# A change to a kernel

A Trainium2 kernel in Tile. Each change is traced through the code before it is run; then its result is given, and at the end why.

## The inputs

From the reference program:

~~~python
kernel_name = 'mk_gnn_resnorm_d2_gnn_r8_920a73'
~~~

The reference program's inputs, by name, type and shape:

~~~text
x: float32 [6250, 160]
src: int32 [200000]
dst: int32 [200000]
edge_attr_10: float32 [200000, 10]
edge_attr_4: float32 [200000, 4]
node_vec1: float32 [6250, 1]
L0_gnn_W1: float32 [64, 64]
L0_gnn_W2: float32 [32, 64]
L0_gnn_W3: float32 [64, 32]
L0_gnn_W4: float32 [32, 32]
L0_gnn_W5: float32 [32, 32]
L0_gnn_Ws: float32 [64, 64]
L0_gnn_Wv: float32 [32, 32]
L1_gnn_W_si0: float32 [64, 64]
L1_gnn_W_si1: float32 [32, 32]
L1_gnn_W_l1_0: float32 [64, 64]
L1_gnn_W_l1_1: float32 [32, 32]
L1_gnn_W_l2_00: float32 [64, 64]
L1_gnn_W_l2_10: float32 [32, 64]
L1_gnn_W_l2_01: float32 [64, 32]
L1_gnn_W_l2_11: float32 [32, 32]
L1_gnn_W_fc1: float32 [10, 100]
L1_gnn_W_fc2: float32 [100, 192]
~~~

## The kernel

This version passes the check below. Parts that the changes do not touch are left out, as marked.

~~~python
import math
from contextlib import ExitStack
import concourse.bass as bass
import concourse.tile as tile
from concourse import bass_isa, mybir
from concourse.bass import ds
from concourse.masks import make_identity
from concourse._compat import with_exitstack
F32 = mybir.dt.float32
BF16 = mybir.dt.bfloat16
I32 = mybir.dt.int32
AF = mybir.ActivationFunctionType
ALU = mybir.AluOpType
AX = mybir.AxisListType
PSUM = bass.MemoryType.PSUM
P = 128
N = 6250
E = 200000
D = 160
M0, M1 = 64, 32
J = 4
CH = P * J
NCH = -(-E // CH)
NB = -(-N // P)
EPS = 1e-5
UNROLL = 4
C0 = 1.0 / math.sqrt(M0 + M1)
C1 = math.sqrt(3.0 / (M0 + 2 * M1))
INV3 = 1.0 / math.sqrt(3.0)
INV6 = 1.0 / math.sqrt(6.0)
LIN_S = 1.0 / math.sqrt(M0)
# ... lines 32 to 44 stand in the diff
               w00, w10, w01, w11, wfc1, wfc2, out):
    nc = tc.nc
    weights = (w1t, w2t, w3t, w4t, w5t, ws, wv, wsi0, wsi1, wl10, wl11, w00, w10, w01, w11, wfc1, wfc2)
# ... lines 48 to 112 stand in the diff
    const = ctx.enter_context(tc.tile_pool(name="const", bufs=1))
    dram = ctx.enter_context(tc.tile_pool(name="dram", bufs=1, space=bass.MemoryType.DRAM))
# ... lines 115 to 120 stand in the diff
    nc.vector.memset(zero, 0.0)
    a_sb = const.tile([P, NB], F32, name="a_sb")
    wb = const.tile([P, 5, D], F32, name="wb")
    wn = const.tile([P, 2 * D], F32, name="wn")
    wn2 = const.tile([M1, 2 * D], F32, name="wn2")
    wc = const.tile([P, 5, D], F32, name="wc")
    fc1 = const.tile([P, 100], F32, name="fc1")
    fc2 = const.tile([100, 192], F32, name="fc2")
    def clear(k):
        nc.scalar.activation(acc[:, k, :], zero[:, 0:1].to_broadcast([P, NW]), AF.Copy)
    def prepare(wp, wpp):
        nc.sync.dma_start(a_sb, avec)
        for w in (wb, wn, wn2, wc):
# ... lines 134 to 142 stand in the diff
        nc.sync.dma_start(wvs, wv)
        def product(name, wt, right, scale):
            k, m = wt.shape
            n = right.shape[1]
            ts = wp.tile([k, m], F32, name=name + "_t")
            nc.sync.dma_start(ts, wt)
            pp = wpp.tile([P, D], F32, name="ph")[:m, :n]
            nc.tensor.matmul(pp, ts, right, start=True, stop=True)
            r = wp.tile([m, n], F32, name=name + "_s")
            nc.scalar.activation(r, pp, AF.Copy, scale=scale)
            return r
        p1 = product("p1", w1t, wss, C0 * LIN_S)
        p2 = product("p2", w2t, wss, C0 * INV3 * LIN_S)
        p3 = product("p3", w3t, wvs, C1 * INV3 * LIN_V)
# ... lines 157 to 163 stand in the diff
        for half in range(2):
            put(0, half, half, p1, None)
            for i in range(3):
                put(i + 1, half, half, p3, i)
        for i in range(3):
            put(0, 2 + i, 0, p4, i)
            put(i + 1, 2 + i, 0, p2, None)
            put((i + 2) % 3 + 1, 2 + (i + 1) % 3, 0, p5, i)
            put((i + 1) % 3 + 1, 2 + (i + 2) % 3, 0, p5, i, -1.0)
        for o, (w_0, w_1) in enumerate(((wl10, wl11), (wsi0, wsi1))):
            nc.sync.dma_start(wn[0:M0, o * D:o * D + M0], w_0)
            for i in range(2):
                nc.sync.dma_start(wn[M0 + M1 * i:M0 + M1 * (i + 1),
                                     o * D + M0 + M1 * i:o * D + M0 + M1 * (i + 1)], w_1)
            nc.sync.dma_start(wn2[:, o * D + 128:o * D + 160], w_1)
# ... lines 179 to 207 stand in the diff
            s.enter_context(tc.manual_schedule())
# ... lines 209 to 223 stand in the diff
                    attributes(c // 32 + 1)
            def attributes(b):
                n = min(32, NCH - 32 * b)
                if n <= 0:
                    return
                raw = RAW[b] = hp.tile([P, 512], F32, name="raw", bufs=1)
                if n < 32:
                    nc.vector.memset(raw, 0.0)
                for q in range(4):
                    nc.sync.dma_start(raw[32 * q:32 * q + n, :],
                                      sh[32 * b:32 * b + n, 32 * q:32 * q + 32, :].rearrange("c p f -> c (p f)"))
            def turn(b):
                if b in RAW:
                    SH[b] = hp.tile([P, 16, 32], F32, name="sh")
                    nc.vector.transpose(SH[b], RAW.pop(b).rearrange("r (p f) -> r f p", f=16))
            def onehot(c):
                if c == 0:
# ... lines 241 to 261 stand in the diff
                h = H.pop(c)
                for q in range(0, J, 2):
                    pw = pp.tile([P, 2, 192], F32, name="pw")
# ... lines 265 to 322 stand in the diff
            def projected(name, pool, weights, b):
                r = rows(b)
                po = T[name, b] = pool.tile([P, D], F32, name=name)
                for g in range(5):
                    lhs = acc[:, g, b * P:b * P + r]
                    nc.tensor.matmul(po[:r], lhs, weights[:, g, :], start=(g == 0), stop=(g == 4))
            def deviation(b):
                r = rows(b)
                sd = T["sd", b] = np_.tile([P, 1], F32, name="sd")
                nc.scalar.activation(sd[:r], T["mv", b][:r, 1:2], AF.Sqrt, bias=eps[:r])
            def moments(b, z):
                r = rows(b)
                stats = np_.tile([P, 6], F32, name="stats")
                nc.vector.bn_stats(stats[:r], z[:r])
                mv = T["mv", b] = np_.tile([P, 2], F32, name="mv")
                nc.vector.bn_aggr(mv[:r], stats[:r])
            def normed(name, b):
                r = rows(b)
                rs = np_.tile([P, 1], F32, name="rs")
                nc.vector.reciprocal(rs[:r], T.pop(("sd", b))[:r])
# ... lines 343 to 351 stand in the diff
                r = rows(b)
                rl = T["rl", b] = np_.tile([P, D], F32, name="rl")
                nc.scalar.activation(rl[:r], T.pop(("ph", b))[:r], AF.Relu)
                nc.scalar.activation(acc[:, :, b * P:b * P + r], zero[:, :, None].to_broadcast([P, 5, r]), AF.Copy)
            def residual(b):
                r = rows(b)
                z = T["z", b] = np_.tile([P, D], F32, name="z")
                nc.vector.scalar_tensor_tensor(z[:r], T.pop(("xt", b))[:r], 2.0, T.pop(("rl", b))[:r],
                                               op0=ALU.mult, op1=ALU.add)
                moments(b, z)
            def turned(b):
                r = rows(b)
                x1 = T["x1", b]
                xp = T["xp", b] = pn.tile([P, 2, P], F32, name="xp")
                nc.tensor.transpose(xp[:, 0, :r], x1[:r, 0:P], ident[:r, :r])
                nc.tensor.transpose(xp[:M1, 1, :r], x1[:r, P:D], ident[:r, :r])
            def kept(b):
                r = rows(b)
                xp = T.pop(("xp", b))
                xT = T["xT", b] = np_.tile([P, 2, P], F32, name="xT")
                nc.scalar.activation(xT[:, 0, :r], xp[:, 0, :r], AF.Copy)
                nc.scalar.activation(xT[:M1, 1, :r], xp[:M1, 1, :r], AF.Copy)
            def linear(b):
                r = rows(b)
                xT = T.pop(("xT", b))
                pl = T["pl", b] = pn.tile([P, 2 * D], F32, name="pl")
                nc.tensor.matmul(pl[:r], xT[:, 0, :r], wn, start=True, stop=False)
                nc.tensor.matmul(pl[:r], xT[:M1, 1, :r], wn2, start=False, stop=True)
            def written(b):
                r = rows(b)
                pl = T.pop(("pl", b))
                y = np_.tile([P, D], F32, name="y")
                nc.scalar.activation(y[:r], pl[:r, 0:D], AF.Copy, scale=a_sb[:r, b:b + 1])
                nc.scalar.dma_start(ytab[b * P:b * P + r, :], y[:r])
                base = np_.tile([P, D], F32, name="base")
                nc.vector.scalar_tensor_tensor(base[:r], pl[:r, D:2 * D], a_sb[:r, b:b + 1], T.pop(("x1", b))[:r],
# ... lines 388 to 395 stand in the diff
                for g in range(5):
                    lhs = acc[:, g, b * P:b * P + r]
                    nc.tensor.matmul(po[:r], lhs, wc[:, g, :], start=(g == 0), stop=(g == 4))
            def residual_last(b):
                r = rows(b)
                z = T["z", b] = np_.tile([P, D], F32, name="z")
                nc.vector.scalar_tensor_tensor(z[:r], T.pop(("po", b))[:r], a_sb[:r, b:b + 1],
                                               T.pop(("base", b))[:r], op0=ALU.mult, op1=ALU.add)
                moments(b, z)
            def sent(b):
# ... lines 406 to 421 stand in the diff
                            f(b)
                if not layer and t < 5:
# ... lines 424 to 433 stand in the diff
            w00, w10, w01, w11, wfc1, wfc2, out):
    nc = tc.nc
    const = ctx.enter_context(tc.tile_pool(name="any_const", bufs=1))
    dram = ctx.enter_context(tc.tile_pool(name="any_dram", bufs=1, space=bass.MemoryType.DRAM))
    ytab = dram.tile([N, D], F32, name="ytab")
    dsts = rel.bitcast(I32)
    nc.sync.dma_start(dsts, dst)
    a_sb = const.tile([P, NB], F32, name="a_sb")
    nc.sync.dma_start(a_sb, avec)
    ident = const.tile([P, P], F32, name="ident")
    make_identity(nc, ident)
    iota = const.tile([P, P], F32, name="iota")
    nc.gpsimd.iota(iota, pattern=[[1, P]], base=0, channel_multiplier=0,
                   allow_small_or_imprecise_dtypes=True)
    blk = const.tile([P, NB], F32, name="blk")
    nc.gpsimd.iota(blk, pattern=[[P, NB]], base=0, channel_multiplier=0,
                   allow_small_or_imprecise_dtypes=True)
    zl = const.tile([P, P], BF16, name="zl")
    nc.vector.memset(zl, 0.0)
    zr = const.tile([P, 512], BF16, name="zr")
    nc.vector.memset(zr, 0.0)
    eps = const.tile([P, 1], F32, name="eps")
    nc.vector.memset(eps, EPS)
    bnd = const.tile([1, 2, NB], I32, name="bnd")
    with tc.tile_pool(name="any_rng", bufs=1) as rp, tc.tile_pool(name="any_rngp", bufs=1, space=PSUM) as rpp:
        dstf = rp.tile([P, NCH, J], F32, name="dstf")
        nc.vector.tensor_copy(dstf, dsts)
        mm = rp.tile([P, 2, NCH], F32, name="mm")
        nc.vector.tensor_reduce(mm[:, 0, :], dstf, AX.X, ALU.max)
        nc.vector.tensor_reduce(mm[:, 1, :], dstf, AX.X, ALU.min)
        nc.vector.tensor_scalar(mm[:, 1, :], mm[:, 1, :], -1.0, None, op0=ALU.mult)
        mx = rp.tile([P, 2, NCH], F32, name="mx")
        nc.gpsimd.partition_all_reduce(mx.rearrange("p a c -> p (a c)"), mm.rearrange("p a c -> p (a c)"),
                                       P, bass_isa.ReduceOp.max)
        ends = rp.tile([P, 2], F32, name="ends")
        nc.gpsimd.iota(ends[:, 0:1], pattern=[[0, 1]], base=0, channel_multiplier=P,
                       allow_small_or_imprecise_dtypes=True)
        nc.vector.tensor_scalar(ends[:, 1:2], ends[:, 0:1], -1.0, float(-P), op0=ALU.mult, op1=ALU.add)
        cs = rp.tile([P, 2, NCH], F32, name="cs")
        nc.gpsimd.iota(cs[:, 0, :], pattern=[[1, NCH]], base=1, channel_multiplier=0,
                       allow_small_or_imprecise_dtypes=True)
        nc.vector.tensor_scalar(cs[:, 1, :], cs[:, 0, :], -1.0, float(NCH + 1), op0=ALU.mult, op1=ALU.add)
        t = rp.tile([P, NCH], F32, name="t")
        nc.vector.tensor_scalar(t, mx[:, 1, :], ends[:, 1:2], None, op0=ALU.is_gt)
        touch = rp.tile([P, NCH], F32, name="touch")
        nc.vector.scalar_tensor_tensor(touch, mx[:, 0, :], ends[:, 0:1], t, op0=ALU.is_ge, op1=ALU.mult)
        nc.vector.tensor_mul(cs, cs, touch[:, None, :].to_broadcast([P, 2, NCH]))
        far = rp.tile([P, 2], F32, name="far")
        nc.vector.tensor_reduce(far, cs, AX.X, ALU.max)
        st = rp.tile([P, 2], F32, name="st")
        nc.vector.tensor_scalar(st[:, 0:1], far[:, 1:2], -1.0, float(NCH), op0=ALU.mult, op1=ALU.add)
        nc.vector.tensor_sub(st[:, 1:2], far[:, 0:1], st[:, 0:1])
        nc.vector.tensor_scalar(st[:, 1:2], st[:, 1:2], 0.0, None, op0=ALU.max)
        nc.vector.tensor_scalar(st[:, 0:1], st[:, 0:1], float(NCH - 1), None, op0=ALU.min)
        for i in range(2):
            pt = rpp.tile([1, P], F32, name="pt")
            nc.tensor.transpose(pt, st[:, i:i + 1], ident)
            nc.vector.tensor_copy(bnd[:, i, :], pt[:, :NB])
    wb = const.tile([P, 5, D], F32, name="wb")
    nc.vector.memset(wb, 0.0)
    wn = const.tile([P, 2 * D], F32, name="wn")
    nc.vector.memset(wn, 0.0)
    wn2 = const.tile([M1, 2 * D], F32, name="wn2")
    nc.vector.memset(wn2, 0.0)
    wc = const.tile([P, 4, D], F32, name="wc")
    nc.vector.memset(wc, 0.0)
    fc1 = const.tile([10, 100], F32, name="fc1")
    nc.scalar.dma_start(fc1, wfc1)
    fc2 = const.tile([100, 192], F32, name="fc2")
    nc.scalar.dma_start(fc2, wfc2)
    with tc.tile_pool(name="any_wp", bufs=1) as wp, tc.tile_pool(name="any_wpp", bufs=2, space=PSUM) as wpp:
        wss = wp.tile([M0, M0], F32, name="wss")
        nc.sync.dma_start(wss, ws)
        wvs = wp.tile([M1, M1], F32, name="wvs")
        nc.sync.dma_start(wvs, wv)
        def product(name, wt, right, scale):
            k, m = wt.shape
            n = right.shape[1]
            ts = wp.tile([k, m], F32, name=name + "_t")
# ... lines 513 to 515 left out
            r = wp.tile([m, n], F32, name=name + "_s")
            nc.scalar.activation(r, pp, AF.Copy, scale=scale)
            return r
        p1 = product("p1", w1t, wss, C0 * LIN_S)
        p2 = product("p2", w2t, wss, C0 * INV3 * LIN_S)
        p3 = product("p3", w3t, wvs, C1 * INV3 * LIN_V)
        p4 = product("p4", w4t, wvs, C1 * INV3 * LIN_V)
        p5 = product("p5", w5t, wvs, C1 * INV6 * LIN_V)
        def put(k, block, half, w, vec, sign=1.0):
            g, r = divmod(5 * k + block, 4)
            cols = slice(0, M0) if vec is None else slice(M0 + M1 * vec, M0 + M1 * (vec + 1))
            nc.vector.tensor_scalar(wb[32 * r:32 * r + 32, g, cols], w[32 * half:32 * half + 32, :],
                                    sign, None, op0=ALU.mult)
# ... lines 529 to 537 left out
        for o, (w_0, w_1) in enumerate(((wl10, wl11), (wsi0, wsi1))):
            nc.sync.dma_start(wn[0:M0, o * D:o * D + M0], w_0)
            for i in range(2):
                nc.sync.dma_start(wn[M0 + M1 * i:M0 + M1 * (i + 1),
                                     o * D + M0 + M1 * i:o * D + M0 + M1 * (i + 1)], w_1)
            nc.sync.dma_start(wn2[:, o * D + 128:o * D + 160], w_1)
        nc.vector.tensor_scalar(wn[0:M0, :], wn[0:M0, :], LIN_S, None, op0=ALU.mult)
        nc.vector.tensor_scalar(wn[M0:P, :], wn[M0:P, :], LIN_V, None, op0=ALU.mult)
        nc.vector.tensor_scalar(wn2, wn2, LIN_V, None, op0=ALU.mult)
        def place(block, half, w, vec):
            g, r = divmod(block, 4)
            cols = slice(0, M0) if vec is None else slice(M0 + M1 * vec, M0 + M1 * (vec + 1))
            nc.scalar.dma_start(wc[32 * r:32 * r + 32, g, cols], w[32 * half:32 * half + 32, :])
        for half in range(2):
            place(half, half, w00, None)
            for i, blocks in enumerate(((6, 7), (8, 10), (11, 12))):
                place(blocks[half], half, w01, i)
        for i, block in enumerate((5, 9, 13)):
            place(2 + i, 0, w11, i)
            place(block, 0, w10, None)
        for g in range(4):
            rows = P if g < 3 else M0
            nc.vector.tensor_scalar(wc[:rows, g, :], wc[:rows, g, :], L2_SCALE, None, op0=ALU.mult)
        for block in (5, 9, 13):
            g, r = divmod(block, 4)
            v = wc[32 * r:32 * r + 32, g, :]
            nc.vector.tensor_scalar(v, v, INV3, None, op0=ALU.mult)
    base = const.tile([P, NB, D], F32, name="base")
    def sums(layer, table, acc):
        width = acc.shape[2]
        banks = -(-width // 512)
        with ExitStack() as s:
            pipe_pool = s.enter_context(tc.tile_pool(name=f"any_pipe{layer}", bufs=1))
            work = s.enter_context(tc.tile_pool(name=f"any_work{layer}", bufs=3))
            ps_acc = s.enter_context(tc.tile_pool(name=f"any_psa{layer}", bufs=1, space=PSUM))
            ps_w = s.enter_context(tc.tile_pool(name=f"any_psw{layer}", bufs=2, space=PSUM)) if layer else None
            with tc.For_i(0, NB, 1) as b:
                lo = nc.values_load(bnd[0:1, 0, ds(b, 1)], min_val=0, max_val=NCH - 1,
                                    skip_runtime_bounds_check_because="clamped on chip")
                n = nc.values_load(bnd[0:1, 1, ds(b, 1)], min_val=0, max_val=NCH,
                                   skip_runtime_bounds_check_because="counts chunks")
                ids = work.tile([P, P], F32, name="ids", bufs=1)
                first = work.tile([P, 1], F32, name="first", bufs=1)
                nc.vector.tensor_copy(first, blk[:, ds(b, 1)])
                nc.vector.tensor_scalar(ids, iota, first, None, op0=ALU.add)
                ps = ps_acc.tile([P, banks, 512], F32, name="ps")
                for k in range(banks):
                    nc.tensor.matmul(ps[:, k, :], zl, zr, start=True, stop=False, skip_group_check=True)
                def chunk(i):
                    return nc.s_assert_within(lo + i, 0, NCH - 1,
                                              skip_runtime_bounds_check_because="lo + n is at most NCH")
                def load(pipe, i):
                    c = chunk(i)
                    idx = pipe.intermediate_tile([P, J], I32, name="idx")
                    nc.gpsimd.tensor_copy(idx, srcs[:, ds(c, 1), :].rearrange("p a j -> p (a j)"))
                    g = [pipe.intermediate_tile([P, D], F32, name=f"g{j}") for j in range(J)]
                    for j in range(J):
                        nc.gpsimd.indirect_dma_start(
                            out=g[j], out_offset=None, in_=table,
                            in_offset=bass.IndirectOffsetOnAxis(ap=idx[:, j:j + 1], axis=0))
                    s4 = pipe.intermediate_tile([P, J, 4], F32, name="s4")
                    nc.sync.dma_start(s4.rearrange("p j k -> p (j k)"),
                                      sh[ds(c, 1), :, :].rearrange("c p f -> p (c f)"))
                    r = (idx, s4, *g)
                    if layer:
                        et = pipe.intermediate_tile([10, CH], F32, name="et")
                        nc.sync.dma_start(et, ea[:, ds(c * CH, CH)])
                        r = (et,) + r
                    return r
                def compute(pipe, i, r):
                    c = chunk(i)
                    if layer:
                        et, *r = r
                    idx, s4, *g = r
                    df = work.tile([P, J], F32, name="df")
                    nc.vector.tensor_copy(df, dsts[:, ds(c, 1), :].rearrange("p a j -> p (a j)"))
                    if layer:
                        ph = ps_w.tile([100, CH], F32, name="ph")
                        nc.tensor.matmul(ph, fc1, et, start=True, stop=True)
                        h = work.tile([100, CH], F32, name="h", bufs=2)
                        nc.scalar.activation(h, ph, AF.Relu, scale=FC_SCALE)
                        hv = h.rearrange("f (p j) -> f j p", j=J)
                    for j in range(J):
                        oh = work.tile([P, P], F32, name="oh")
                        nc.vector.tensor_scalar(oh, ids, df[:, j:j + 1], None, op0=ALU.is_equal)
                        os = work.tile([P, 4, P], F32, name="os")
                        nc.vector.tensor_scalar(os[:, 0, :], ids, df[:, j:j + 1], s4[:, j, 0:1],
                                                op0=ALU.is_equal, op1=ALU.mult)
                        for k in range(1, 4):
                            nc.scalar.activation(os[:, k, :], oh, AF.Copy, scale=s4[:, j, k:k + 1])
                        if layer:
                            pw = ps_w.tile([P, 192], F32, name="pw")
                            nc.tensor.matmul(pw, hv[:, j, :], fc2, start=True, stop=True)
                            m = messages(pw, g[j], work)
                            parts = [m[:, 0:160],
# ... lines 633 to 636 left out
                        else:
                            parts = [g[j]] * 4
                            outs = [ps[:, k // 2, (k % 2) * D:(k % 2) * D + D] for k in range(4)]
                        for k in range(4):
                            nc.tensor.matmul(outs[k], os[:, k, :], parts[k], start=False, stop=False,
                                             skip_group_check=True)
                tc.For_i_pipelined([load, compute], 0, n, pool=pipe_pool, unroll=UNROLL)
                if layer:
                    half = width // 2
# ... lines 646 to 650 left out
    def messages(pw, y, work):
        m = work.tile([P, 384], F32, name="m")
        blocks = m[:, 160:384].rearrange("p (a f) -> p a f", f=32)
        y1 = y[:, M0:].rearrange("p (d u) -> p d u", d=3)
# ... lines 655 to 671 left out
    with tc.tile_pool(name="any_acc0p", bufs=1) as ap0:
        acc = ap0.tile([P, NB, 4 * D], F32, name="acc0")
        sums(0, x, acc)
        with tc.tile_pool(name="any_n0", bufs=3) as np_, tc.tile_pool(name="any_n0t", bufs=1, space=PSUM) as pt, \
                tc.tile_pool(name="any_n0m", bufs=2, space=PSUM) as pm:
            for b in range(NB):
                r = min(P, N - b * P)
                xt = np_.tile([P, D], F32, name="xt")
# ... lines 680 to 683 left out
                at = np_.tile([P, 5, P], F32, name="at")
                nc.vector.tensor_copy(at[:, 0:2, :], tp[:, 0:2, :])
                nc.scalar.activation(at[:, 2:5, :], tp[:, 2:5, :], AF.Copy)
                ph = pm.tile([P, D], F32, name="ph")
# ... lines 688 to 695 left out
                xp = pt.tile([P, 2, P], F32, name="xp")
# ... lines 697 to 709 left out
    with tc.tile_pool(name="any_acc1p", bufs=1) as ap1:
        acc = ap1.tile([P, NB, 448], F32, name="acc1")
        sums(1, ytab, acc)
        with tc.tile_pool(name="any_n1", bufs=3) as np_, tc.tile_pool(name="any_n1t", bufs=2, space=PSUM) as pt, \
                tc.tile_pool(name="any_n1m", bufs=2, space=PSUM) as pm:
            for b in range(NB):
                r = min(P, N - b * P)
                tp = pt.tile([P, 4, P], F32, name="tp")
                at = np_.tile([P, 4, P], F32, name="at")
# ... lines 719 to 724 left out
                po = pm.tile([P, D], F32, name="po")
# ... lines 726 to 734 left out
def kernel(**inputs):
# ... lines 736 to 739 left out
    ep = NCH * CH
    def by_component(v):
        return np.concatenate([v[:, :M0], v[:, M0:].reshape(N, M1, 3).transpose(0, 2, 1).reshape(N, 3 * M1)], 1)
    def padded(v, rows, value=0):
        return np.concatenate([v, np.full((rows - v.shape[0],) + v.shape[1:], value, v.dtype)], 0)
    def ends(v, value):
# ... lines 746 to 771 left out
~~~

## The check

Each version is built for the chip and then run in the instruction-level simulator with its race detector on. The run must end, and the outputs must be finite and agree with the reference within bounds. A version can fail by a data race, a semaphore race, a deadlock, NaN or inf, wrong values, a read of memory that it has not written, or a refusal by the build. The simulator fills memory that was never written with NaN and refuses most reads of bytes that still belong to an earlier tile. Tile gives a tile its slot at its first write; tiles of one tag take their slots in the order in which the code first writes them, while other ready work may be reordered; a deadlock over slots is found when the kernel is built.

## Change 1, to the kernel above

~~~diff
--- before.py
+++ after.py
@@ -32,13 +32,20 @@
 LIN_V = 1.0 / math.sqrt(M1)
 FC_SCALE = math.sqrt(2.0) / math.sqrt(10.0) / math.sqrt(100.0)
 L2_SCALE = 0.5 / math.sqrt(M0 + M1) / math.sqrt(16.0)
-W = 40
+W = 32
 NW = N + W + 2
+HALF = 312
+NWIN = HALF + 2 * (NCH - HALF)
+WIDTHS = ((3, 32), (128, 16), (208, 24), (HALF, 32), (NCH, 24))
 GRING = 8
 PREPARE = 8
 def closing(b):
     f = math.sqrt(min(1.0, P * (b + 1) / N))
     return min(NCH - 1, math.ceil((E * f + 5.0 * math.sqrt(E * f * (1.0 - f))) / CH) - 1)
+def windows(c):
+    return (c,) if c < HALF else (HALF + 2 * (c - HALF), HALF + 2 * (c - HALF) + 1)
+def width(c):
+    return next(w for end, w in WIDTHS if c < end)
 @with_exitstack
 def gnn_kernel(ctx: ExitStack, tc: tile.TileContext, x, src, dst, ea, sh, avec,
                w1t, w2t, w3t, w4t, w5t, ws, wv, wsi0, wsi1, wl10, wl11,
@@ -48,65 +55,78 @@
     keep = ctx.enter_context(tc.tile_pool(name="keep", bufs=1))
     rel = keep.tile([P, NCH, J], F32, name="rel")
     srcs = keep.tile([P, NCH, J], I32, name="srcs")
-    low = keep.tile([1, NCH + 1], I32, name="low")
+    low = keep.tile([1, NWIN + 1], I32, name="low")
     fits = keep.tile([1, 1], I32, name="fits")
     ident = keep.tile([P, P], F32, name="ident")
     iota = keep.tile([P, W], F32, name="iota")
-    early = ctx.enter_context(tc.tile_pool(name="early", bufs=2))
+    early = keep.tile([P, 2, J, D], F32, name="early")
     ahead = {}
     with tc.manual_schedule(), tc.tile_pool(name="ends", bufs=1) as ep:
         dsts = ep.tile([P, NCH, J], I32, name="dsts")
-        closed = ep.tile([1, NCH], F32, name="closed")
+        closed = ep.tile([1, NWIN], F32, name="closed")
+        wide = ep.tile([1, NWIN], F32, name="wide")
+        def fill(row, chunk, end, value):
+            if chunk < end:
+                nc.vector.memset(row[:, windows(chunk)[0]:windows(end - 1)[-1] + 1], float(value))
         ends = [-1] + [closing(b) for b in range(NB)]
         for b in range(NB):
-            if ends[b] < ends[b + 1]:
-                nc.vector.memset(closed[:, ends[b] + 1:ends[b + 1] + 1], float(P * b))
+            fill(closed, ends[b] + 1, ends[b + 1] + 1, P * b)
+        for (end, w), begin in zip(WIDTHS, (0,) + tuple(e for e, _ in WIDTHS)):
+            fill(wide, begin, end, w)
         nc.scalar.dma_start(srcs, src)
         nc.sync.dma_start(dsts, dst)
         nc.gpsimd.iota(iota, pattern=[[1, W]], base=0, channel_multiplier=0,
                        allow_small_or_imprecise_dtypes=True)
         make_identity(nc, ident)
-        ahead[0] = gathered(nc, early, srcs, x, 0)
+        ahead[0] = gathered(nc, early[:, 0], srcs, x, 0)
         nc.vector.tensor_copy(rel, dsts)
-        mm = ep.tile([P, 2, NCH], F32, name="mm")
-        nc.vector.tensor_reduce(mm[:, 0, :], rel, AX.X, ALU.max)
-        nc.vector.tensor_reduce(mm[:, 1, :], rel, AX.X, ALU.min)
-        nc.vector.tensor_scalar(mm[:, 1, :], mm[:, 1, :], -1.0, None, op0=ALU.mult)
-        mx = ep.tile([P, 2, NCH], F32, name="mx")
+        mm = ep.tile([P, 2, NWIN], F32, name="mm")
+        halves = [(slice(64 * h, 64 * h + 64), slice(HALF + h, NWIN, 2), slice(HALF, NCH)) for h in range(2)]
+        parts = [(slice(0, P), slice(0, HALF), slice(0, HALF))] + halves
+        nc.vector.memset(mm[:, :, HALF:NWIN], -2.0 * N)
+        for rows, wins, chunks in parts:
+            nc.vector.tensor_reduce(mm[rows, 0, wins], rel[rows, chunks, :], AX.X, ALU.max)
+            nc.vector.tensor_reduce(mm[rows, 1, wins], rel[rows, chunks, :], AX.X, ALU.min)
+            nc.vector.tensor_scalar(mm[rows, 1, wins], mm[rows, 1, wins], -1.0, None, op0=ALU.mult)
+        mx = ep.tile([P, 2, NWIN], F32, name="mx")
         nc.gpsimd.partition_all_reduce(mx.rearrange("p a c -> p (a c)"), mm.rearrange("p a c -> p (a c)"),
                                        P, bass_isa.ReduceOp.max)
-        ahead[1] = gathered(nc, early, srcs, x, 1)
+        ahead[1] = gathered(nc, early[:, 1], srcs, x, 1)
         nc.vector.memset(low, 0)
-        lowf = ep.tile([1, NCH], F32, name="lowf")
+        lowf = ep.tile([1, NWIN], F32, name="lowf")
         nc.vector.tensor_scalar(lowf, mx[0:1, 1, :], -1.0, 0.0, op0=ALU.mult, op1=ALU.max)
-        nc.vector.tensor_scalar(low[:, 0:NCH], lowf, float(N), None, op0=ALU.min)
+        nc.vector.tensor_scalar(low[:, 0:NWIN], lowf, float(N), None, op0=ALU.min)
         far = ep.tile([1, 4], F32, name="far")
-        span = ep.tile([1, NCH], F32, name="span")
+        span = ep.tile([1, NWIN], F32, name="span")
         nc.vector.tensor_add(span, mx[0:1, 0, :], mx[0:1, 1, :])
+        nc.vector.tensor_sub(span, span, wide)
         nc.vector.tensor_reduce(far[:, 0:1], span, AX.X, ALU.max)
         nc.vector.tensor_reduce(far[:, 1:3], mx[0:1, :, :], AX.X, ALU.max)
         nc.vector.tensor_add(closed, closed, mx[0:1, 1, :])
         nc.vector.tensor_reduce(far[:, 3:4], closed, AX.X, ALU.max)
         lim = ep.tile([1, 4], F32, name="lim")
-        for i, v in enumerate((W, N + 1, 1, 1)):
+        for i, v in enumerate((0, N + 1, 1, 1)):
             nc.vector.memset(lim[:, i:i + 1], float(v))
         nc.vector.tensor_tensor(far, far, lim, op=ALU.is_lt)
         nc.vector.tensor_reduce(fits, far, AX.X, ALU.min)
-        nc.vector.tensor_tensor(rel, rel, mx[:, 1, :, None].to_broadcast([P, NCH, J]), op=ALU.add)
+        for rows, wins, chunks in parts:
+            n = chunks.stop - chunks.start
+            nc.vector.tensor_tensor(rel[rows, chunks, :], rel[rows, chunks, :],
+                                    mx[rows, 1, wins][:, :, None].to_broadcast([rows.stop - rows.start, n, J]),
+                                    op=ALU.add)
     go = nc.values_load(fits[0:1, 0:1], min_val=0, max_val=1,
                         skip_runtime_bounds_check_because="a comparison's result")
     with tc.If(go > 0) as both:
-        windowed(tc, x, srcs, rel, low, ident, iota, ahead, ea, sh, avec, *weights, out)
+        windowed(tc, x, srcs, rel, low, ident, iota, early, ahead, ea, sh, avec, *weights, out)
     with both.Else():
         general(tc, x, srcs, rel, dst, ea, sh, avec, *weights, out)
-def gathered(nc, pool, srcs, table, c):
-    g = pool.tile([P, J, D], F32, name="g")
+def gathered(nc, g, srcs, table, c):
     for j in range(J):
         nc.gpsimd.indirect_dma_start(out=g[:, j, :], out_offset=None, in_=table,
                                      in_offset=bass.IndirectOffsetOnAxis(ap=srcs[:, c, j:j + 1], axis=0))
     return g
 @with_exitstack
-def windowed(ctx: ExitStack, tc: tile.TileContext, x, srcs, rel, low, ident, iota, ahead, ea, sh, avec,
+def windowed(ctx: ExitStack, tc: tile.TileContext, x, srcs, rel, low, ident, iota, early, ahead, ea, sh, avec,
              w1t, w2t, w3t, w4t, w5t, ws, wv, wsi0, wsi1, wl10, wl11,
              w00, w10, w01, w11, wfc1, wfc2, out):
     nc = tc.nc
@@ -115,6 +135,7 @@
     ytab = dram.tile([N, D], F32, name="ytab")
     btab = dram.tile([N, D], F32, name="btab")
     acc = const.tile([P, 5, NW], F32, name="acc")
+    ring = const.tile([P, 3, J, 4, W], F32, name="S")
     eps = const.tile([P, 1], F32, name="eps")
     nc.vector.memset(eps, EPS)
     zero = const.tile([P, 5], F32, name="zero")
@@ -134,9 +155,7 @@
             nc.vector.memset(w, 0.0)
         for r in range(2):
             nc.sync.dma_start(fc1[64 * r:64 * r + 10, :], wfc1)
-        for i, f in enumerate((64, 0)):
-            nc.sync.dma_start(fc2[:, 64 * i:64 * i + 64], wfc2[:, f:f + 64])
-        nc.sync.dma_start(fc2[:, 128:192], wfc2[:, 128:192])
+        nc.sync.dma_start(fc2, wfc2)
         wss = wp.tile([M0, M0], F32, name="wss")
         nc.sync.dma_start(wss, ws)
         wvs = wp.tile([M1, M1], F32, name="wvs")
@@ -157,7 +176,7 @@
         p4 = product("p4", w4t, wvs, C1 * INV3 * LIN_V)
         p5 = product("p5", w5t, wvs, C1 * INV6 * LIN_V)
         def put(k, block, half, w, vec, sign=1.0):
-            g, r = (k, block) if block < 4 else (4, k)
+            g, r = block, k
             cols = slice(0, M0) if vec is None else slice(M0 + M1 * vec, M0 + M1 * (vec + 1))
             nc.vector.tensor_scalar(wb[32 * r:32 * r + 32, g, cols], w[32 * half:32 * half + 32, :],
                                     sign, None, op0=ALU.mult)
@@ -179,29 +198,28 @@
         nc.vector.tensor_scalar(wn[0:M0, :], wn[0:M0, :], LIN_S, None, op0=ALU.mult)
         nc.vector.tensor_scalar(wn[M0:P, :], wn[M0:P, :], LIN_V, None, op0=ALU.mult)
         nc.vector.tensor_scalar(wn2, wn2, LIN_V, None, op0=ALU.mult)
-        vec = [slice(M0 + M1 * i, M0 + M1 * (i + 1)) for i in range(3)]
-        nc.sync.dma_start(wc[32:96, 3, 0:M0], w00)
-        for i, (r, g) in enumerate(((96, 3), (64, 4), (96, 4))):
-            nc.sync.dma_start(wc[r:r + 32, g, vec[i]], w11)
         for i in range(3):
-            nc.sync.dma_start(wc[0:M0, i, vec[i]], w01)
-        thirds = ((64, 0), (96, 1), (0, 4))
-        for r, g in thirds:
-            nc.sync.dma_start(wc[r:r + 32, g, 0:M0], w10)
+            v = slice(M0 + M1 * i, M0 + M1 * (i + 1))
+            nc.sync.dma_start(wc[0:32, 2 + i, v], w11)
+            for f in range(2):
+                nc.sync.dma_start(wc[32 * i + 32:32 * i + 64, f, v], w01[32 * f:32 * f + 32, :])
+            nc.sync.dma_start(wc[32 * i + 32:32 * i + 64, 2 + i, 0:M0], w10)
+        for f in range(2):
+            nc.sync.dma_start(wc[0:32, f, 0:M0], w00[32 * f:32 * f + 32, :])
         nc.vector.tensor_scalar(wc, wc, L2_SCALE, None, op0=ALU.mult)
-        for r, g in thirds:
-            nc.vector.tensor_scalar(wc[r:r + 32, g, 0:M0], wc[r:r + 32, g, 0:M0], INV3, None, op0=ALU.mult)
-    def sums(layer, table, gp, hp, sp):
+        for i in range(3):
+            w = wc[32 * i + 32:32 * i + 64, 2 + i, 0:M0]
+            nc.vector.tensor_scalar(w, w, INV3, None, op0=ALU.mult)
+    def sums(layer, table, gp, hp):
         with ExitStack() as s:
             wp = s.enter_context(tc.tile_pool(name=f"w{layer}", bufs=2))
             np_ = s.enter_context(tc.tile_pool(name=f"n{layer}", bufs=2))
-            po = s.enter_context(tc.tile_pool(name=f"po{layer}", bufs=1, space=PSUM))
             if not layer:
                 pn = s.enter_context(tc.tile_pool(name="pn", bufs=1, space=PSUM))
                 up = s.enter_context(tc.tile_pool(name="up", bufs=1))
-            pa = s.enter_context(tc.tile_pool(name=f"pa{layer}", bufs=2 if layer else 4, space=PSUM))
+            pa = s.enter_context(tc.tile_pool(name=f"pa{layer}", bufs=3 if layer else 5, space=PSUM))
             if layer:
-                xp = s.enter_context(tc.tile_pool(name="xp", bufs=2))
+                xp = s.enter_context(tc.tile_pool(name="xp", bufs=1))
                 ph_ = s.enter_context(tc.tile_pool(name="ph", bufs=1, space=PSUM))
                 pp = s.enter_context(tc.tile_pool(name="pp", bufs=2, space=PSUM))
                 pl_ = s.enter_context(tc.tile_pool(name="pl", bufs=1, space=PSUM))
@@ -209,15 +227,23 @@
             G, S, SH, ET, H, M, PA, AT, RAW = {}, {}, {}, {}, {}, {}, {}, {}, {}
             def load(c):
                 if layer or c not in ahead:
-                    G[c] = gathered(nc, gp, srcs, table, c)
+                    G[c] = gathered(nc, gp.tile([P, J, D], F32, name="g"), srcs, table, c)
                 else:
                     G[c] = ahead.pop(c)
-                if c % 2 == 0 and layer:
-                    n = min(2, NCH - c)
-                    et = ET[c // 2] = xp.tile([P, 2, CH // 2], F32, name="et")
-                    part = ea[:, c * CH:(c + n) * CH].rearrange("f (c h e) -> f c h e", c=n, h=2)
-                    for r in range(2):
-                        nc.sync.dma_start(et[64 * r:64 * r + 10, :n, :], part[:, :, r, :])
+                if c % 4 == 0 and layer:
+                    if c % 8:
+                        et = xp.tile([P, 2, CH], F32, name="et")
+                    else:
+                        et = early.rearrange("p a j d -> p (a j d)")
+                        et = et[:, :2 * CH].rearrange("p (s e) -> p s e", s=2)
+                    ET[c // 4] = et
+                    for i in range(2):
+                        if c + 4 <= NCH:
+                            nc.sync.dma_start(et[64 * i:64 * i + 10, :, :],
+                                              ea[:, c * CH:(c + 4) * CH].rearrange("f (s i e) -> f s i e", s=2, i=2)[:, :, i, :])
+                        else:
+                            for k in range(c + i, NCH, 2):
+                                nc.sync.dma_start(et[64 * i:64 * i + 10, (k - c) // 2, :], ea[:, k * CH:(k + 1) * CH])
                 if c == 0:
                     attributes(0)
                 if c % 32 == 12:
@@ -241,21 +267,23 @@
                     turn(0)
                 if c % 32 == 20:
                     turn(c // 32 + 1)
-                oh = po.tile([P, J, W], F32, name="oh")
-                nc.vector.tensor_tensor(oh, iota[:, None, :].to_broadcast([P, J, W]),
-                                        rel[:, c, :, None].to_broadcast([P, J, W]), op=ALU.is_equal)
-                S[c] = sp.tile([P, J, 4, W], F32, name="S")
+                w = width(c)
+                oh = hp.tile([P, J, W], F32, name="oh", bufs=1)
+                nc.vector.tensor_tensor(oh[:, :, :w], iota[:, None, :w].to_broadcast([P, J, w]),
+                                        rel[:, c, :, None].to_broadcast([P, J, w]), op=ALU.is_equal)
+                S[c] = ring[:, c % 3]
                 attr = SH[c // 32][:, :, c % 32].rearrange("p (j k) -> p j k", j=J)
-                nc.vector.tensor_tensor(S[c], oh[:, :, None, :].to_broadcast([P, J, 4, W]),
-                                        attr[:, :, :, None].to_broadcast([P, J, 4, W]), op=ALU.mult)
+                nc.vector.tensor_tensor(S[c][:, :, :, :w], oh[:, :, None, :w].to_broadcast([P, J, 4, w]),
+                                        attr[:, :, :, None].to_broadcast([P, J, 4, w]), op=ALU.mult)
             def hidden(c):
-                ph = ph_.tile([100, 2, CH], F32, name="ph")
-                for r in range(2):
-                    nc.tensor.matmul(ph[:, r, 0:CH // 2], fc1[64 * r:64 * r + 10, :],
-                                     ET[c // 2][64 * r:64 * r + 10, c % 2, :], start=True, stop=True)
+                if c % 2 == 0:
+                    ph = H["p"] = ph_.tile([100, 2, CH], F32, name="ph")
+                    for i in range(min(2, NCH - c)):
+                        g = 64 * i
+                        nc.tensor.matmul(ph[:, i, :], fc1[g:g + 10, :], ET[c // 4][g:g + 10, c % 4 // 2, :],
+                                         start=True, stop=True)
                 H[c] = wp.tile([100, J, P], F32, name="h")
-                nc.scalar.activation(H[c].rearrange("f j (r p) -> f j r p", r=2),
-                                     ph[:, :, 0:CH // 2].rearrange("f r (p j) -> f j r p", j=J),
+                nc.scalar.activation(H[c], H["p"][:, c % 2, :].rearrange("f (p j) -> f j p", j=J),
                                      AF.Relu, scale=FC_SCALE)
             def message(c):
                 m = M[c] = wp.tile([P, J, 320], F32, name="m")
@@ -265,58 +293,42 @@
                     for j in range(2):
                         nc.tensor.matmul(pw[:, j, :], h[:, q + j, :], fc2, start=True, stop=True)
                     y = G[c][:, q:q + 2, :]
-                    mq = m[:, q:q + 2, :]
+                    mq = m[:, q:q + 2, :].rearrange("p j (a u) -> p j a u", a=2)
                     nc.vector.tensor_tensor(
-                        mq.rearrange("p j (a u) -> p j a u", a=2)[:, :, :, 0:64],
-                        pw[:, :, 0:128].rearrange("p j (a u) -> p j a u", a=2),
+                        mq[:, :, :, 0:64], pw[:, :, 0:128].rearrange("p j (a u) -> p j a u", a=2),
                         y[:, :, None, 0:64].to_broadcast([P, 2, 2, 64]), op=ALU.mult)
                     y1 = y[:, :, 64:160].rearrange("p j (d u) -> p j d u", d=3)
-                    for f, w in ((224, 128), (64, 160)):
+                    for a, w in ((0, 128), (1, 160)):
                         nc.vector.tensor_tensor(
-                            mq[:, :, f:f + 96].rearrange("p j (d u) -> p j d u", d=3), y1,
+                            mq[:, :, a, 64:160].rearrange("p j (d u) -> p j d u", d=3), y1,
                             pw[:, :, None, w:w + 32].to_broadcast([P, 2, 3, 32]), op=ALU.mult)
-            def repeat(c):
-                M[c] = wp.tile([P, J, P], F32, name="r", bufs=3)
-                nc.scalar.activation(M[c].rearrange("p j (k f) -> p j k f", k=4),
-                                     G[c][:, :, None, 128:160].to_broadcast([P, J, 4, 32]), AF.Copy)
             def matmuls(c):
                 one = S.pop(c)
-                if layer:
-                    t = M.pop(c)
-                    ab = PA[c] = pa.tile([P, 5, W], F32, name="ab")
-                    parts = [(ab[:, 0:3, :], slice(0, 128), slice(1, 4)),
-                             (ab[:, 3:5, :], slice(128, 256), slice(0, 4, 3)),
-                             (ab[64:128, 4, :], slice(256, 320), slice(0, 1))]
-                    for o, f, k in parts:
-                        for j in range(J):
-                            nc.tensor.matmul(o, t[:, j, f], one[:, j, k, :], start=(j == 0), stop=(j == J - 1),
-                                             skip_group_check=True)
-                else:
-                    t, r = G[c], M.pop(c)
-                    ab = PA[c] = pa.tile([P, 8, W], F32, name="ab")
-                    for j in range(J):
-                        nc.tensor.matmul(ab[:, 0:4, :], t[:, j, 0:128], one[:, j, :, :],
+                t = M.pop(c) if layer else G[c]
+                n = t.shape[2]
+                h = P // len(windows(c))
+                PA[c] = [pa.tile([P, n], F32, name="ab") for w in windows(c)]
+                for j in range(J):
+                    for i, ab in enumerate(PA[c]):
+                        nc.tensor.matmul(ab, one[h * i:h * i + h, j, :, :], t[h * i:h * i + h, j, :],
                                          start=(j == 0), stop=(j == J - 1), skip_group_check=True)
-                    for j in range(J):
-                        nc.tensor.matmul(ab[:, 4:8, :], r[:, j, :], one[:, j, :, :], start=(j == 0), stop=(j == J - 1), skip_group_check=True)
                 del G[c]
             def add(c):
-                if c % 8 == 0:
-                    n = min(8, NCH - c)
-                    _, AT[c // 8] = nc.values_load_multi_w_load_instructions(
-                        low[0:1, c:c + n], engines=[mybir.EngineType.DVE], min_val=0, max_val=N,
-                        skip_runtime_bounds_check_because="clamped on chip")
-                at = AT[c // 8][c % 8]
-                ab = PA.pop(c)
-                def into(rows, g, part):
-                    v = acc[rows, g, ds(at, W)]
-                    nc.vector.tensor_tensor(v, v, part, op=ALU.add)
-                if layer:
-                    into(slice(0, 128), slice(0, 5), ab)
-                else:
-                    into(slice(0, 128), slice(0, 4), ab[:, 0:4, :])
-                    for k in range(4):
-                        into(slice(32 * k, 32 * k + 32), 4, ab[32 * k:32 * k + 32, 4 + k, :])
+                for w, ab in zip(windows(c), PA.pop(c)):
+                    if w % 8 == 0:
+                        n = min(8, NWIN - w)
+                        _, AT[w // 8] = nc.values_load_multi_w_load_instructions(
+                            low[0:1, w:w + n], engines=[mybir.EngineType.DVE], min_val=0, max_val=N,
+                            skip_runtime_bounds_check_because="clamped on chip")
+                    tr = np_.tile([P, 5, W], F32, name="tr", bufs=1)
+                    blocks = ab.rearrange("p (l b f) -> p l b f", b=5, f=32)
+                    if layer:
+                        nc.vector.transpose(tr, blocks[:, 1])
+                        nc.vector.transpose(tr[0:32], blocks[0:32, 0])
+                    else:
+                        nc.vector.transpose(tr, blocks[:, 0])
+                    v = acc[:, :, ds(AT[w // 8][w % 8], width(c))]
+                    nc.vector.tensor_tensor(v, v, tr[:, :, :width(c)], op=ALU.add)
             T = {}
             def rows(b):
                 return min(P, N - b * P)
@@ -343,9 +355,18 @@
                 o = T[name, b] = T.pop(("z", b))
                 nc.vector.tensor_scalar(o[:r], o[:r], T.pop(("mv", b))[:r, 0:1], rs[:r],
                                         op0=ALU.subtract, op1=ALU.mult)
+            def rows_of(name, table, b):
+                k = 2 if layer else 4
+                if b % k == 0:
+                    n = min(k, N // P - b)
+                    some = T[name + "s", b // k] = np_.tile([P, k, D], F32, name=name)
+                    if n > 0:
+                        nc.sync.dma_start(some[:, :n, :], table[b * P:(b + n) * P, :].rearrange("(t p) d -> p t d", p=P))
+                    else:
+                        nc.sync.dma_start(some[:rows(b), 0, :], table[b * P:b * P + rows(b), :])
+                T[name, b] = T[name + "s", b // k][:, b % k, :]
             def fetch(b):
-                xt = T["xt", b] = np_.tile([P, D], F32, name="xt")
-                nc.sync.dma_start(xt[:rows(b)], x[b * P:b * P + rows(b), :])
+                rows_of("xt", x, b)
             def project(b):
                 projected("ph", pn, wb, b)
             def rectify(b):
@@ -388,8 +409,7 @@
                                                op0=ALU.mult, op1=ALU.add)
                 nc.sync.dma_start(btab[b * P:b * P + r, :], base[:r])
             def fetch_base(b):
-                base = T["base", b] = np_.tile([P, D], F32, name="base")
-                nc.sync.dma_start(base[:rows(b)], btab[b * P:b * P + rows(b), :])
+                rows_of("base", btab, b)
             def project_last(b):
                 r = rows(b)
                 po = T["po", b] = pl_.tile([P, D], F32, name="po")
@@ -406,16 +426,17 @@
                 normed("o", b)
                 nc.sync.dma_start(out[b * P:b * P + rows(b), :], T.pop(("o", b))[:rows(b)])
             if layer:
-                stages = [(load, 0), (onehot, 1), (hidden, 1), (message, 2), (matmuls, 3), (add, 4)]
+                stages = [(load, 0), (onehot, 1), (hidden, 1), (add, 4), (message, 2), (matmuls, 3)]
                 parts = [(fetch_base, 3), (project_last, 5), (residual_last, 6), (deviation, 7), (sent, 8)]
             else:
-                stages = [(load, 0), (onehot, 1), (repeat, 1), (matmuls, 2), (add, 5)]
+                stages = [(load, 0), (onehot, 1), (add, lambda c: 5 if c < HALF else 3), (matmuls, 2)]
                 parts = [(fetch, 4), (project, 6), (rectify, 7), (residual, 8), (deviation, 9),
                          (lambda b: normed("x1", b), 10), (turned, 11), (kept, 12), (linear, 13), (written, 14)]
             for t in range(NCH + 15):
                 for f, lag in stages:
-                    if 0 <= t - lag < NCH:
-                        f(t - lag)
+                    for c in range(max(0, t - 5), min(NCH, t + 1)):
+                        if t - c == (lag(c) if callable(lag) else lag):
+                            f(c)
                 for f, lag in parts:
                     for b in range(NB):
                         if closing(b) == t - lag:
@@ -424,10 +445,9 @@
                     clear(t)
                 if not layer and t == PREPARE:
                     prepare(up, pn)
-    with tc.tile_pool(name="g", bufs=GRING) as gp, tc.tile_pool(name="sh", bufs=2) as hp, \
-            tc.tile_pool(name="S", bufs=3) as sp:
-        sums(0, x, gp, hp, sp)
-        sums(1, ytab, gp, hp, sp)
+    with tc.tile_pool(name="g", bufs=GRING) as gp, tc.tile_pool(name="sh", bufs=2) as hp:
+        sums(0, x, gp, hp)
+        sums(1, ytab, gp, hp)
 @with_exitstack
 def general(ctx: ExitStack, tc: tile.TileContext, x, srcs, rel, dst, ea, sh, avec,
             w1t, w2t, w3t, w4t, w5t, ws, wv, wsi0, wsi1, wl10, wl11,
~~~

### Trace

1. Hunks in order.
 - Constants: `W = 32`, `HALF`, `NWIN`, `WIDTHS`, `windows`, `width`.
 - Prologue: `low`, `closed`, `wide`, `mm`, `mx` go per window; `early` becomes one tile in `keep`; `rel` is offset per half.
 - `windowed`: `ring` in `const` replaces pool `S`; `fc2` loads straight; `put` and `wc` get a new layout.
 - PSUM pools: `po` goes, `pa` becomes 5 and 3.
 - `load`: `et` covers four chunks, alternating `early` and `xp`.
 - `onehot`: `oh` in SBUF, partial width.
 - `hidden`: two chunks per `ph`. `message`: new column order.
 - `repeat` is removed; `matmuls` swaps operands and may make two `ab`; `add` transposes through `tr`.
 - `rows_of` groups fetches; stage order and lags change.

2. Window counts. NCH = 391, so NWIN = 312 + 2*79 = 470. `slice(312, 470, 2)` and `slice(313, 470, 2)` both hold 79 entries, matching chunks 312..390. `windows(390)` is (468, 469), the last two. `closing(48)` = 390, so `fill` covers all of `closed`; the `WIDTHS` intervals cover all of `wide`. Rows that do not belong to a half hold `-2.0 * N` from the memset, so the all-partition max ignores them. The `rel` add uses shapes [128, 312, 4] and [64, 79, 4], with both inputs starting at one partition. The limit `span - wide < 0` matches the old `span < W`; a miss goes to `general`, which is also a full answer.

3. Does a matmul read never-written columns of `ring`? `onehot` writes only `[:, :, :, :w]`, while `one[h * i:h * i + h, j, :, :]` reads all 32. Chunks 0, 1, 2 go to slots 0, 1, 2 with `width` 32, from `(3, 32)`. Each slot is thus full before a narrow chunk reaches it. Chunk 3 (width 16) leaves finite old columns 16..31, which become PSUM rows 32k+16..32k+31. After the transpose those are columns 16..31 of `tr`, and `tr[:, :, :width(c)]` drops them. Layer 1 finds the slots already full.

4. Ring reuse. In layer 1 at t, `onehot(t-1)` overwrites the slot of chunk t-4, whose matmuls were traced at t-1. In layer 0 matmuls come at lag 2, earlier still. It is one tile with tracked overlaps, so the write waits for the reads.

5. Layout in layer 0. `ab` row is 32k+w and column 32b+f; `tr[32k+f, b, w]` follows, as with `SH`. `put` now has `g, r = block, k`, the same mapping, and `projected` pairs `acc[:, g]` with `weights[:, g]`. All five blocks agree.

6. Layout in layer 1. `m` half 0 is fc columns 0:64 times y0, then 128:160 times y1; half 1 is 64:128 times y0, then 160:192 times y1. All 128 rows take half 1, then `tr[0:32]` takes half 0 for k = 0. So k = 0 feeds w00 in blocks 0, 1 and w11 in 2..4: `wc[0:32, f, 0:M0]` and `wc[0:32, 2 + i, v]`. For k = i+1, blocks 0, 1 feed w01 in vector column i, and block 2+i feeds w10 with INV3. The old code paired the same products: its features 0:128 (fc 64:128, then 160) took k 1..3. The off-diagonal blocks meet zeroed `wc`.

7. PSUM banks. Layer 0: `ph`, `xp`, `pl` take 3 and `pa` 5, total 8. Layer 1: `pa` 3 (1280 B each), `ph` 4096 B for two, `pw` 2, `po` 1, total 8. Each `ab` has its own bank, so row tiles 0 and 64 of a split chunk never share one; the same holds for the two halves of `ph`.

8. Can `pa` run dry at the lag change? At t = 314, `add(309)` runs, then `matmuls(312)` makes two tiles; live are 310, 311, 312a, 312b, four of five. At t = 315, `add(310)` and `add(312)` run before `matmuls(313)`; live are 311, 313a, 313b. At t = 316, 311 and 313 drain before 314 is made. Even strict rotation works: 313b takes 310's slot and 314a takes 311's. In layer 1, two tiles drain before two are made, within three. No cycle.

9. Window registers. `add(312)` loads `AT[39]` while `AT[38][7]` is still wanted by chunk 311; the dictionary entries are separate, so the value is not renamed. The last load is w = 464 with n = 6. The largest end is 6250 + 32 = 6282, below NW = 6284.

10. Does clearing destroy an early add? `add(0)` comes at t = 5 and the last `clear` at t = 4. `project(b)` is at closing+6; adds are at lag 5 or 3, so all needed chunks precede it. Later windows start at or past the next block by the `closed` check, so `rectify` does not touch them. Layer 1 adds at 4 and projects at 5.

11. `et`. Chunk 4q+2s+i sits at partition 64i, slot s; `hidden` reads `g = 64 * i` and `c % 4 // 2`. The tail c = 388 writes chunks 388 and 390 at partition 0, and 389 at 64, slot 0; `hidden(390)` does one matmul. The `early` half is rewritten at c = 8, after chunks 0..3 were used by t = 3. In layer 0 its gathers were consumed by `matmuls(0)` and `matmuls(1)`. The view takes 1024 of 1280 floats.

12. `rows_of`. N//P = 48. At b = 44, n = 4; at b = 48, n = 0 and 106 rows are read. Layer 1: b = 46 gives n = 2. Later blocks of a group are only sliced, with `r` = 128. Layer 1 reads `btab` after `written(48)` at t = 404, inside 406 trips. Two slots suffice: the group 44..47 ends with `residual(47)` at 395, and the group of 48 takes the slot of 40..43.

13. Space in layer 1, in padded bytes.
 - `keep`: 6272 + 6272 + 1888 + 32 + 512 + 128 + 5120 = 20224.
 - `const`: 125696 + 6144 + 64 + 224 + 3200 + 2560 + 3200 + 416 + 768 = 142272.
 - `g` 20480; `hp` 2048 + 4096 + 512 = 6656.
 - `w1` 4096 + 10240; `et` 4096; `base` 2560, `tr` 640, `z` 1280, four small tags 256.
 The total is 212800 against about 208 KiB by the Trainium skill's SBUF page. It fits with little over. Layer 0 drops `h`, `m`, `et`; its `np_` is about 13 KB, so it is lower. The sum holds unless the builder reserves more, which no printed line shows. `general` grows by 288 B of `keep`; its total cannot be formed.

14. Operand legality. `nc.vector.transpose` reads fp32 PSUM, which the PSUM page allows VectorE, and writes SBUF, with one tensor input. The `acc` add has both SBUF inputs at partition 0. `oh` and `attr` also start at 0. Matmuls stay at N = 160, 320 or 512, within one bank, with 128 stationary columns.

15. Weighing. No race, stale read or wrong mapping was met. The riskiest new access is the full 32-column read of `ring`, closed by `(3, 32)` filling all three slots and by `:width(c)` in `add`. The remaining doubt is the small SBUF margin, which would give a build refusal. The forecast is a pass.

Verdict before the run: it passes the check (chance of passing: 77 in 100).

### Result

The version passed the check. It also gave the right result on a Trainium2 chip.

## Why change 1 passed

A near version deadlocked:

~~~text
DeadlockException: Deadlock detected!
Tile g_13603 (needed by I-13604, InstDMACopy from kernel.py::242) is waiting for a slot of tag 'g' (without tag= or offset=, a tile's tag is its name) of pool 'early' (bufs=1); all of that tag's slots are held by g_136.
Tile g_13897 (needed by I-13900, InstDMACopy from kernel.py::126) is waiting for a slot of tag 'g' (without tag= or offset=, a tile's tag is its name) of pool 'g' (bufs=8); all of that tag's slots are held by g_13590, g_13611, g_13635, g_13667, g_13707, g_13768, g_13812, g_13853.
If the tiles on a line above must be live at the same time, raise bufs= for their tag or give some of them another tag.
[cut]
~~~

From that version to this one (the hunks that bear on the fault; 5 others are left out):

~~~diff
--- before.py
+++ after.py
@@ -60,5 +60,5 @@
     ident = keep.tile([P, P], F32, name="ident")
     iota = keep.tile([P, W], F32, name="iota")
-    early = ctx.enter_context(tc.tile_pool(name="early", bufs=1))
+    early = keep.tile([P, 2, J, D], F32, name="early")
     ahead = {}
     with tc.manual_schedule(), tc.tile_pool(name="ends", bufs=1) as ep:
@@ -79,6 +79,5 @@
                        allow_small_or_imprecise_dtypes=True)
         make_identity(nc, ident)
-        first = early.tile([P, 2, J, D], F32, name="g")
-        ahead[0] = gathered(nc, first[:, 0], srcs, x, 0)
+        ahead[0] = gathered(nc, early[:, 0], srcs, x, 0)
         nc.vector.tensor_copy(rel, dsts)
         mm = ep.tile([P, 2, NWIN], F32, name="mm")
@@ -93,5 +92,5 @@
         nc.gpsimd.partition_all_reduce(mx.rearrange("p a c -> p (a c)"), mm.rearrange("p a c -> p (a c)"),
                                        P, bass_isa.ReduceOp.max)
-        ahead[1] = gathered(nc, first[:, 1], srcs, x, 1)
+        ahead[1] = gathered(nc, early[:, 1], srcs, x, 1)
         nc.vector.memset(low, 0)
         lowf = ep.tile([1, NWIN], F32, name="lowf")
@@ -235,5 +235,5 @@
                         et = xp.tile([P, 2, CH], F32, name="et")
                     else:
-                        et = early.tile([P, 2, J, D], F32, name="g").rearrange("p a j d -> p (a j d)")
+                        et = early.rearrange("p a j d -> p (a j d)")
                         et = et[:, :2 * CH].rearrange("p (s e) -> p s e", s=2)
                     ET[c // 4] = et
~~~

The most breakable place is the reuse of the layer-0 gather buffer for layer 1's `et`. Here `early = keep.tile([P, 2, J, D], F32, name="early")` is one tile that stays live, and `load` only takes a view: `et = early.rearrange("p a j d -> p (a j d)")`. Nothing there asks for a slot; the new writes are ordered after the old reads by Tile's tracked accesses.

The near version drew both from the pool `early` with `bufs=1` under tag `g`: first `first = early.tile(...)` before `tc.If(go > 0)`, then `early.tile(...)` again in `load`, inside the If. The message says g_13603 waits while g_136 holds the only slot. It does not say why g_136 is not released. Likely the release of a tile filled before the If and used inside it cannot fall inside it, since an If is scheduled as a unit.

The second line follows from the first. Without `et` there is no `hidden`, no `message` and no `matmuls`, so the eight `g` tiles of chunks 0 to 7 stay held and chunk 8's gather, likely g_13897, waits.

The deciding rule, from the message, is that a new tile waits while its tag's slots are held. Other lines differ too, but the printed part of the message names only `early` and `g`. In the original kernel, `early` had `bufs=2` and two tiles, with no later request.

The trace in hindsight. The forecast was right, but for a partial reason. Step 11 came nearest: it saw that the gathers in `early` were "consumed by `matmuls(0)` and `matmuls(1)`" before reuse. It did not ask whether a slot must be released, which the near version's run shows is the real risk. Step 15 named `ring` as riskiest; `early` was riskier.

The last sentence of step 14 is false: "Matmuls stay at N = 160, 320 or 512" omits the matmul into `pw[:, j, :]` with `fc2`, N = 192, and "128 stationary columns" omits `fc1`, which has 100.

Step 13's 212800 of about 208 KiB recounts. Its doubt about what the builder reserves is settled as far as the pass shows that the version fits; the pass also settles the `pa` rotation of step 8.

To carry over. When a buffer filled before an If is reused inside it, check whether the reuse requests a new slot of a tag held by the outer tile or only takes a view of one persistent tile.
